# A change to a kernel

A Trainium2 kernel in raw Bass. Each change is traced through the code before it is run; then its result is given, and at the end why.

## The inputs

From the reference program:

~~~python
kernel_name = 'mk_xattn_ffn_d1_seqx_r4_1ac5d1'
~~~

The reference program's inputs, by name, type and shape:

~~~text
x: float32 [8, 256, 512]
ctx_2048: float32 [8, 256, 512]
_lenS2: int32 [8]
L0_xattn_w_q: float32 [512, 512]
L0_xattn_b_q: float32 [512]
L0_xattn_w_k: float32 [512, 512]
L0_xattn_b_k: float32 [512]
L0_xattn_w_v: float32 [512, 512]
L0_xattn_b_v: float32 [512]
L0_xattn_w_k_img: float32 [512, 512]
L0_xattn_b_k_img: float32 [512]
L0_xattn_w_v_img: float32 [512, 512]
L0_xattn_b_v_img: float32 [512]
L0_xattn_w_o: float32 [512, 512]
L0_xattn_b_o: float32 [512]
L0_xattn_g_q: float32 [512]
L0_xattn_g_k: float32 [512]
L0_xattn_g_k_img: float32 [512]
L0_ffn_router_weight: float32 [8, 512]
L0_ffn_router_bias: float32 [8]
L0_ffn_gate_up_proj: float32 [8, 512, 1024]
L0_ffn_gate_up_proj_bias: float32 [8, 1024]
L0_ffn_down_proj: float32 [8, 512, 512]
L0_ffn_down_proj_bias: float32 [8, 512]
~~~

## The kernel

This version passes the check below. Parts that the changes do not touch are left out, as marked.

~~~python
from collections import defaultdict
from contextlib import ExitStack
import numpy as np
import concourse.bass as bass
from concourse import mybir
F32 = mybir.dt.float32
F32R = mybir.dt.float32r
BF16 = mybir.dt.bfloat16
U32 = mybir.dt.uint32
I32 = mybir.dt.int32
ALU = mybir.AluOpType
ACT = mybir.ActivationFunctionType
AX = mybir.AxisListType.X
B = 8
S = 256
D = 512
NH = 16
HD = 32
C = 4
NE = 8
# ... lines 21 to 23 left out
SCALE = 1.0 / float(np.sqrt(np.float32(HD)))
ALPHA = 1.702
LIMIT = 7.0
NT = 24
# ... lines 28 to 137 left out
TURNS = [use for *_, use in sorted([(step(i, "turn"), 0, r, ("x", i, r)) for i in range(1, NT) for r in rows(i)]
                                   + [(step(i, "act"), 1, 0, ("s", i, 0)) for i in range(NT) if KIND[i] == "S"])]
def turned_in(use):
    return 3 if use == ("x", 0, 0) else 4 + TURNS.index(use) % 2
def down_bank(n):
# ... lines 143 to 160 stand in the diff
    "G.first1": 616, "S.blankf": 292, "V.tiles0": 610, "V.tiles1": 618, "V.tiles2": 626, "V.tiles3": 631,
    "V.sum0": 236, "V.sum1": 277, "V.sum2": 329, "V.sum3": 374,
}
END = {
    "G.ol3": 385, "r0": 458, "r1": 499, "A.r0": 445, "A.r1": 517, "V.row0": 446, "V.res0": 443, "V.res1": 458,
    "G.root2_0": 406, "G.root2_1": 473, "V.row1": 489, "router": 499, "V.choose": 524, "A.gap": 527,
    "V.weigh": 527, "rank": 542, "V.place": 556, "S.out0": 430, "S.out1": 477, "G.slots0": 548, "G.first0": 427,
    "G.slots1": 589, "G.first1": 488,
# ... lines 169 to 183 stand in the diff
BY_ACT = {"k0", "k1", "v0", "v1", "m0", "m1", "m2", "m3", "r0", "r1"}
def tiles_at(s, name):
    return () if (s - E0) % 2 else tile_at((s - E0) // 2, name)
def parts_at(s, name, n):
    return sorted((i, m) for m in range(n) for i in tiles_at(s, f"{name}{m}"))
PARTS = defaultdict(list)
for _b in range(B):
    for _n in AT:
# ... lines 192 to 199 stand in the diff
    return sum((name in BY_ACT) == (engine == "act") for _, _, name, _ in USES[k][:n])
class Program:
# ... lines 202 to 204 left out
    def wait_ge(self, semaphore, n):
        if n > self.past.get(id(semaphore), 0):
            self.engine.wait_ge(semaphore, n)
            self.past[id(semaphore)] = n
class Own:
    def __init__(self, program, semaphore):
        self.program = program
        self.semaphore = semaphore
        self.n = 0
    def done(self, instruction):
        instruction.then_inc(self.semaphore, 1)
# ... lines 216 to 222 stand in the diff
        named = {}
        def S_(name):
            if name not in named:
                named[name] = top.enter_context(nc.semaphore(name))
            return named[name]
        def sb(ctx, name, shape, dt=F32, side=None):
            return ctx.enter_context(nc.sbuf_tensor(name, shape, dt, side=side))
        quad = top.enter_context(nc.psum_tensor("quad", [128, 4, 512], F32))
        bank = [quad[:, j, :] for j in range(4)] + [top.enter_context(nc.psum_tensor(f"bank{i}", [128, 512], F32))[:] for i in range(4, 8)]
        def emptied(name, b):
            k, i = place_of(name, b), PLACE[name, b]
            engine = "act" if name in BY_ACT else "dve"
            return S_(f"bank{k}_{engine}"), count(k, engine, i + 1)
        def bank_free(P, name, b):
            i = PLACE[name, b]
            if i:
                P.wait_ge(*emptied(*USES[place_of(name, b)][i - 1][2:]))
# ... lines 240 to 244 left out
        def bank_done(P, k):
            for engine in ("dve", "act"):
                P.wait_ge(S_(f"bank{k}_{engine}"), count(k, engine, len(USES[k])))
# ... lines 248 to 259 left out
        NL2 = cmt[0:2, 58:59]
# ... lines 261 to 287 left out
        br = sb(top, "br", [128, 3 * D], F32R)
# ... lines 289 to 291 left out
        ctx = ExitStack()
        WH = [sb(ctx, f"wh{i}", [128, C * D], F32R) for i in range(3)]
        WL = [sb(ctx, f"wl{i}", [128, C * D], F32R) for i in range(3)]
        cr = sb(ctx, "cr", [128, C * S])
        cth = sb(ctx, "cth", [128, C * S], F32R)
        ctl = sb(ctx, "ctl", [128, C * S], F32R)
# ... lines 298 to 310 stand in the diff
        sel = sb(ctx, "sel", [128, C, 128], F32R)
        st6 = sb(ctx, "st6", [128, 2, 6])
        mv = sb(ctx, "mv", [128, 2, 2])
# ... lines 314 to 320 stand in the diff
            kqh[k].append(sb(ctx, f"{n}h1", [128, C, S], F32R))
            kql[k].append(sb(ctx, f"{n}l1", [128, C, S], F32R))
# ... lines 323 to 332 left out
        xb = [sb(ctx, f"xb{i}", [128, 2, D]) for i in range(2)]
# ... lines 334 to 356 left out
        wraw = [pt[i][:].rearrange("p j n -> p (j n)") for i in range(2)]
        gkr = xb[1][:, 0, :]
# ... lines 359 to 365 stand in the diff
        dump = hr[1][0:1, :]
        UNITS = ("k0", "q0", "k1", "q1", "v0", "v1")
        gbt = br[32:48, :]
# ... lines 369 to 377 left out
        xh = [sb(top, "xh0", [128, C, S], F32R)]
        xl = [sb(top, "xl0", [128, C, S], F32R)]
# ... lines 380 to 383 left out
        xh.append(sb(top, "xh1", [128, C, S], F32R))
        xl.append(sb(top, "xl1", [128, C, S], F32R))
# ... lines 386 to 399 left out
            return 16 * sum(len(rows(j)) for j in range(i % 3, i + 1, 3))
        def half_of(tile, t):
# ... lines 402 to 408 stand in the diff
            P.wait_ge(S_("value"), 4 * (B - 1))
        def over_attention(P):
            over_weights(P)
            P.wait_ge(S_("o_proj"), 2 * B)
        def over(P):
# ... lines 414 to 416 left out
            P.wait_ge(S_("slots"), B)
            for t in range(2):
                P.wait_ge(S_(f"d_ob{t}"), 32 * B // 2)
                P.wait_ge(S_(f"d_sc{t}"), 32 * B)
        def tensor(e):
            P = Program(e)
            def three(o, lh, ll, rh, rl, low, first):
                for c in range(C):
                    P.wait_ge(low, first + c + 1)
                    e.matmul(o, lh[c], rh[c], start=c == 0, stop=False)
                    e.matmul(o, lh[c], rl[c], start=False, stop=False)
                    e.matmul(o, ll[c], rh[c], start=False, stop=False)
            def turn(o, src, n):
# ... lines 430 to 447 stand in the diff
                    P.wait_ge(S_("ctx_lo"), 2 * b + t + 1)
                w = W[name[0]]
                bank_free(P, name, b)
                o = bank[BANK[name]]
                for c in range(C):
                    P.wait_ge(S_("w_lo"), C * w + c + 1)
# ... lines 454 to 468 stand in the diff
                kh, qh = (kqh[i][b % 2] for i in range(2))
                kl, ql = (kql[i][b % 2] for i in range(2))
                P.wait_ge(*emptied("hq1", b))
                quad_free(P, f"peak{g}", b)
                for t in range(2):
                    for m, (l, r) in enumerate(((qh, kh), (qh, kl), (ql, kh))):
# ... lines 475 to 479 left out
            def turn_max(b, g):
                P.wait_ge(S_("peak_out"), 4 * b + g + 1)
                bank_free(P, f"m{g}", b)
                turn(bank[5], mx[:].rearrange("p t n -> p (t n)"), 2).then_inc(S_("m_turned"), 1)
            def probs(b, g):
                kh, qh = (kqh[i][b % 2] for i in range(2))
                kl, ql = (kql[i][b % 2] for i in range(2))
                P.wait_ge(*emptied(f"m{g}", b))
                P.wait_ge(S_("sel_set"), 1)
# ... lines 489 to 499 left out
            def values(b, g):
                v = 4 * b + g
                P.wait_ge(S_("prob"), v + 1)
                P.wait_ge(*emptied("v0", b))
                P.wait_ge(*emptied("v1", b))
# ... lines 505 to 522 left out
            def out_project(b, t):
                lh = [oh_[:, c, t * 128:(t + 1) * 128] for c in range(C)]
                ll = [ol_[:, c, t * 128:(t + 1) * 128] for c in range(C)]
                rh = [WH[3][:, c * D:(c + 1) * D] for c in range(C)]
# ... lines 527 to 533 left out
                e.matmul(o, one2[:], br[:, 2 * D:3 * D], start=False, stop=True).then_inc(S_("o_proj"), 1)
            def turn_rows(b, t):
                P.wait_ge(S_("hr"), 2 * b + t + 1)
                bank_free(P, f"r{t}", b)
                turn(bank[6], hr[t], 4).then_inc(S_("r_turned"), 1)
# ... lines 539 to 570 left out
            def turn_x(i):
                for r in rows(i):
                    P.wait_ge(S_(f"d_xs{i % 3}"), xs_loads(i))
                    turn(turn_bank(("x", i, r)), xs[i % 3][:, r, :], 4).then_inc(S_("x_turned"), 1)
            def bank_of_tile(i, u):
# ... lines 576 to 578 left out
                P.wait_ge(S_("prob"), 4 * B)
# ... lines 580 to 584 left out
            def gate_up(i, m):
                p = i % 2
                k = bank_of_tile(i, m)
                for h in range(2):
                    o = k[:, h * 256:(h + 1) * 256]
                    for c in range(C):
# ... lines 591 to 593 left out
                        ll = wl[p][c // 2][:, off:off + 128]
# ... lines 595 to 598 left out
            def gates_or_ups(i, h):
                p = i % 2
                o = bank_of_tile(i, h)
                for c in range(C):
                    P.wait_ge(S_(f"e_lo{c // 2}"), i + 1)
                    off = (c % 2) * 1024 + h * 512
                    rh = wh[p][c // 2][:, off:off + 512]
# ... lines 606 to 611 left out
                e.matmul(o, oh16[i % 3][:], br[:, h * 512:(h + 1) * 512], start=False, stop=True).then_inc(S_("gate_up"), 1)
            def turn_act(i):
                P.wait_ge(S_("s_act"), SI[i] + 1)
                turn(turn_bank(("s", i, 0)), sgs, 4).then_inc(S_("s_turned"), 1)
            def down(i, r):
# ... lines 617 to 619 left out
                ll = [al[p][:, c, r * 128:(r + 1) * 128] for c in range(C)]
                rh = [wh[p][2][:, c * D:(c + 1) * D] for c in range(C)]
# ... lines 622 to 630 left out
                three(bank[down_bank(n)], lh, ll, rh, rl, low, first)
                P.wait_ge(S_("oh16"), i + 1)
# ... lines 633 to 641 stand in the diff
                for i in range(4):
                    for b in at(s, "h" + UNITS[i]):
# ... lines 644 to 664 left out
                for i in tiles_at(s, "turn"):
# ... lines 666 to 675 left out
        def vector(e):
            P = Program(e)
            own = Own(P, S_("dve_own"))
            e.memset(ones[:], 8.0).then_inc(S_("ones_set"), 1)
# ... lines 680 to 720 stand in the diff
                P.wait_ge(S_("d_tri"), 16)
                e.tensor_copy(tri[:], trir).then_inc(S_("tri_set"), 1)
                P.wait_ge(S_("d_gg"), 16)
                P.wait_ge(S_("d_gk"), 16)
                e.tensor_tensor(gg[:], gg[:], gkr, ALU.mult).then_inc(S_("gg_set"), 1)
            def more_constants():
                own.done(e.tensor_copy(run[:], ERANK))
# ... lines 728 to 734 stand in the diff
                P.wait_ge(*emptied("fold", 0))
                own.done(e.tensor_copy(brh[:, 0:D], brr))
                own.wait()
                e.scalar_tensor_tensor(out=br[0:2, 2 * D:3 * D], in0=brh[:, 0:D].bitcast(F32), scalar=NL2, in1=brr,
                                       op0=ALU.mult, op1=ALU.add).then_inc(S_("bo_set"), 1)
            def bias_table():
                P.wait_ge(S_("d_gb"), 48)
                P.wait_ge(S_("br_clear"), 1)
                P.wait_ge(S_("proj"), 10)
                for h in range(3):
                    own.done(e.tensor_copy(gbt[:, h * D:(h + 1) * D], gbr[h]))
                own.wait()
                for h in range(3):
                    i = e.scalar_tensor_tensor(out=gbt[:, h * D:(h + 1) * D], in0=gbt[:, h * D:(h + 1) * D].bitcast(F32), scalar=NLG, in1=gbr[h],
                                               op0=ALU.mult, op1=ALU.add)
# ... lines 750 to 763 stand in the diff
                P.wait_ge(S_("logit"), 4 * (b - 1))
                e.tensor_tensor(kql[i % 2][b % 2][:, :, t * 128:(t + 1) * 128], bank[6].rearrange("p (c n) -> p c n", c=4),
                                kqh[i % 2][b % 2][:, :, t * 128:(t + 1) * 128].bitcast(F32), ALU.subtract
                                ).then_inc(emptied("h" + UNITS[i], b)[0], 1)
# ... lines 768 to 779 left out
            def divide(b, g):
# ... lines 781 to 783 left out
                own.wait()
                own.done(e.reciprocal(r8[:], den[:].rearrange("p (k n) -> p k n", n=32)[:, :, 0]))
                own.wait()
                own.done(e.transpose(rec[:].rearrange("p (k n) -> p k n", n=32), r8[:].unsqueeze(2).to_broadcast([128, 8, 32])))
                own.wait()
                P.wait_ge(S_("o_lo"), v - 1)
                e.tensor_tensor(of[v % 2][:], bank[7][:, 0:256], rec[:], ALU.mult).then_inc(emptied(f"val{g}", b)[0], 1)
            def residual(b, t):
# ... lines 792 to 794 left out
                e.tensor_tensor(xb[b % 2][:, t, :], bank[BANK[f"o{t}"]], xb[b % 2][:, t, :], ALU.add).then_inc(emptied(f"o{t}", b)[0], 1)
                P.wait_ge(*emptied(f"o{t}", b))
                own.done(e.bn_stats(st6B[:], xb[b % 2][:, t, :]))
                own.wait()
                P.wait_ge(S_("hr"), n - 1)
                e.bn_aggr(mvB[t][:], st6B[:]).then_inc(S_("var2"), 1)
            def norm_rows(b, t):
# ... lines 802 to 807 left out
                own.wait()
                P.wait_ge(S_("gbt"), 1)
                P.wait_ge(S_("d_dump"), 16)
                e.tensor_scalar(hr[t][:, 0:512], xb[b % 2][:, t, :], mvB[t][:, 0:1], rsB[t][:, 0:1], ALU.subtract, ALU.mult).then_inc(S_("hr"), 1)
            def choose(b):
                P.wait_ge(S_("logits"), b + 1)
                P.wait_ge(S_("d_cm"), 16)
                e.tensor_tensor(lg[:].rearrange("p t e -> p (t e)"), bank[place_of("router", b)][:, 0:16], RB, ALU.add).then_inc(emptied("router", b)[0], 1)
                P.wait_ge(*emptied("router", b))
                for t in range(2):
                    own.done(e.max(m8[:, t, :], lg[:, t, :]))
                own.wait()
                P.wait_ge(S_("gap_exp"), b)
                e.tensor_tensor(dd[:], m8[:, :, 1], m8[:, :, 0], ALU.subtract).then_inc(S_("gap"), 1)
                for t in range(2):
                    own.done(e.max_index(ix[:, t, :], m8[:, t, :], lg[:, t, :]))
                own.wait()
                own.done(e.tensor_copy(ixf[:], ix[:]))
                own.wait()
                own.done(e.tensor_tensor(oht[:], IOTA, ixf[:, :, 0:2].unsqueeze(3).to_broadcast([128, 2, 2, NE]), ALU.is_equal))
                own.wait()
                P.wait_ge(S_("ranked"), b)
                e.tensor_tensor(M[:], oht[:, :, 0, :], oht[:, :, 1, :], ALU.add).then_inc(S_("picked"), 1)
            def weigh(b):
# ... lines 832 to 847 left out
            def place(b):
# ... lines 849 to 940 left out
            def split_low(i, part):
# ... lines 942 to 954 left out
                e.tensor_tensor(wl[p][part][:], raw[part][:, 0:GW], wh[p][part][:].bitcast(F32),
                                ALU.subtract).then_inc(S_(f"e_lo{part}"), 1)
            def x_low(i):
                p = i % 2
                for r in rows(i):
                    P.wait_ge(S_("x_hi"), RI[i] + r + 1)
                    k = turned_in(("x", i, r))
                    e.tensor_tensor(xl[p][:, :, r * 128:(r + 1) * 128], bank[k].rearrange("p (c n) -> p c n", c=4),
                                    xh[p][:, :, r * 128:(r + 1) * 128].bitcast(F32), ALU.subtract).then_inc(S_("x_lo"), 1)
# ... lines 964 to 966 left out
                e.tensor_tensor(pw[:, 0:n, :], xs[i % 3][:, 0:n, 512:520], ohE[:, i, :].unsqueeze(1).to_broadcast([128, n, NE]),
                                ALU.mult).then_inc(S_("pw"), 1)
# ... lines 969 to 983 left out
            def activate(n):
# ... lines 985 to 991 left out
                e.tensor_tensor(sg[q][:], up[q][:], sg[q][:], ALU.mult).then_inc(S_("glu"), 1)
            def activate_low(n):
# ... lines 994 to 996 left out
                e.tensor_tensor(al[p][:, m, :], sg[n % 3][:], ah[p][:, m, :].bitcast(F32), ALU.subtract).then_inc(S_("act_lo"), 1)
            def gates(i):
# ... lines 999 to 1002 left out
            def ups(i):
# ... lines 1004 to 1009 left out
                e.tensor_tensor(sgs[:], gus[:, 1, :], sgs[:], ALU.mult).then_inc(S_("s_act"), 1)
            def turned_low(i):
# ... lines 1012 to 1014 left out
                e.tensor_tensor(al[p][:, :, 0:128], bank[k].rearrange("p (c n) -> p c n", c=4),
                                ah[p][:, :, 0:128].bitcast(F32), ALU.subtract).then_inc(S_("s_lo"), 1)
            for s in range(FIRST, LAST):
# ... lines 1018 to 1023 stand in the diff
                    first_constants()
                if s == ONCE["V.gates"]:
                    bias_table()
                if s == ONCE["V.more"]:
# ... lines 1028 to 1038 stand in the diff
                for i in range(4):
                    for b in at(s, "V.l" + UNITS[i]):
# ... lines 1041 to 1080 left out
                    for i in tiles_at(s, f"V.w{part}"):
                        split_low(i, part)
# ... lines 1083 to 1093 stand in the diff
            def context_high(b, t):
                P.wait_ge(S_("d_c"), 16 * (b + 1))
# ... lines 1096 to 1105 stand in the diff
                if u == 2:
                    P.wait_ge(S_("sel_set"), 1)
                P.wait_ge(S_("h_turned"), u - 2)
                e.activation(pf[u % 3][:], bank[BANK[UNITS[i]]], ACT.Copy, scale=sr[i][:, 0:1]).then_inc(emptied(UNITS[i], b)[0], 1)
            def head_high(b, i):
                t = i // 2
                P.wait_ge(S_("h_turned"), 4 * b + i + 1)
                P.wait_ge(S_("logit"), 4 * (b - 1))
                e.activation(kqh[i % 2][b % 2][:, :, t * 128:(t + 1) * 128], bank[6].rearrange("p (c n) -> p c n", c=4),
                             ACT.Copy).then_inc(S_("h_hi"), 1)
            def value_copy(b, t):
                P.wait_ge(S_("proj"), 6 * b + 5 + t)
                P.wait_ge(S_("value"), 4 * (b - 1))
                e.activation(vt[b % 2][:, t * D:(t + 1) * D], bank[BANK[f"v{t}"]], ACT.Copy).then_inc(emptied(f"v{t}", b)[0], 1)
            def max_copy(b, g):
                P.wait_ge(S_("m_turned"), 4 * b + g + 1)
                P.wait_ge(S_("logit"), 4 * b + g - 1)
                e.activation(nm[g % 2][:], bank[5][:, 0:256], ACT.Copy).then_inc(emptied(f"m{g}", b)[0], 1)
            def probs(b, g):
# ... lines 1125 to 1129 left out
                e.activation(pt[v % 2][:].rearrange("p j n -> p (j n)"), quad[:].rearrange("p j n -> p (j n)"), ACT.Exp,
                             scale=SCALE).then_inc(S_("prob"), 1)
            def out_high(b, g):
                v = 4 * b + g
                P.wait_ge(*emptied(f"val{g}", b))
                P.wait_ge(S_("o_proj"), 2 * b)
                P.wait_ge(S_("bo_set"), 1)
                e.activation(oh_[:, g, :], of[v % 2][:], ACT.Copy).then_inc(S_("o_hi"), 1)
            def row_copy(b, t):
# ... lines 1139 to 1141 left out
                e.activation(h2t[t][:], bank[6], ACT.Copy).then_inc(emptied(f"r{t}", b)[0], 1)
            def split_high(i, part):
# ... lines 1144 to 1152 left out
                e.activation(wh[p][part][:], raw[part][:, 0:GW], ACT.Copy).then_inc(S_(f"e_hi{part}"), 1)
            def x_high(i):
                p = i % 2
                for r in rows(i):
# ... lines 1157 to 1159 left out
                    e.activation(xh[p][:, :, r * 128:(r + 1) * 128], bank[k].rearrange("p (c n) -> p c n", c=4),
                                 ACT.Copy).then_inc(S_("x_hi"), 1)
            def up_and_sigmoid(i, m):
# ... lines 1163 to 1167 left out
                e.activation(up[q][:], bank[u % 4][:, 256:512], ACT.Identity, bias=gb[i % 2][:, 4 + m:5 + m]).then_inc(S_("up_in"), 1)
                P.wait_ge(S_("act_lo"), n - 2)
                e.activation(sg[q][:], ga[q][:], ACT.Sigmoid, scale=ALPHA).then_inc(S_("sigm"), 1)
# ... lines 1171 to 1182 left out
            def turned_high(i):
# ... lines 1184 to 1189 left out
                e.activation(ah[p][:, :, 0:128], bank[k].rearrange("p (c n) -> p c n", c=4), ACT.Copy).then_inc(S_("s_hi"), 1)
            def scale_rows(i, r):
# ... lines 1192 to 1195 left out
                e.activation(ys[n % 2][:], bank[down_bank(n)], ACT.Copy, scale=ww[i % 3][:, r:r + 1]).then_inc(S_("scaled"), 1)
            for s in range(FIRST, LAST):
# ... lines 1198 to 1227 left out
                for b in at(s, "A.gap"):
                    P.wait_ge(S_("gap"), b + 1)
# ... lines 1230 to 1246 left out
        def gpsimd(e):
            P = Program(e)
            own = Own(P, S_("pool_own"))
            e.memset(br[:].bitcast(F32), 0.0).then_inc(S_("br_clear"), 1)
            own.done(e.memset(dump, 0.0))
            own.wait()
            e.memset(dump[:, 520:521], float(SKIP)).then_inc(S_("dump_set"), 1)
            P.wait_ge(S_("half_set"), 1)
            def root(dst, var, tmp, eps, exponent, sem):
                own.done(e.tensor_scalar(tmp, var, eps, None, ALU.add))
                own.wait()
                e.tensor_tensor(dst, tmp, exponent, ALU.pow).then_inc(sem, 1)
            def context_low(b, t):
# ... lines 1260 to 1265 stand in the diff
                P.wait_ge(S_("pw"), i - 2)
                if i == 0:
# ... lines 1268 to 1271 left out
                for t in range(2):
                    P.wait_ge(S_(f"d_sf{t}"), 32 * FB)
                    if i >= HEADS:
                        P.wait_ge(S_(f"d_sc{t}"), 32 * B)
# ... lines 1276 to 1287 left out
            def add_rows(i):
                P.wait_ge(S_("ti"), i + 1)
                for t in range(2):
                    P.wait_ge(S_(f"d_ob{t}"), 32 * B // 2)
# ... lines 1292 to 1298 left out
                        bounds_check=T - 1, oob_is_err=False, compute_op=ALU.add).then_inc(S_(f"d_add{n % 2}"), 16)
            for s in range(FIRST, LAST):
# ... lines 1301 to 1309 stand in the diff
                        u = 4 * b + i
                        P.wait_ge(S_("squared"), u + 1)
                        P.wait_ge(*emptied(UNITS[i], b - 1) if b else (S_("squared"), 0))
                        root(sr[i][:], ss[i][:], ms[i][:], RMS_EPS, half[:, 0:1], S_("root"))
                for g in range(4):
                    for b in at(s, f"G.ol{g}"):
# ... lines 1316 to 1318 left out
                        e.tensor_tensor(ol_[:, g, :], of[v % 2][:], oh_[:, g, :].bitcast(F32), ALU.subtract).then_inc(S_("o_lo"), 1)
# ... lines 1320 to 1346 left out
                for part in range(3):
                    for i in tiles_at(s, f"G.w{part}"):
                        fetch_w(i, part)
                for i in tiles_at(s, "G.add"):
                    add_rows(i)
# ... lines 1352 to 1359 stand in the diff
            def load_weight(w):
                if w >= 2:
                    P.wait_ge(S_("w_lo"), C * (w - 1))
                e.dma_start(wraw[w % 2], wqkvo[w]).then_inc(S_(f"d_w{w}"), 16)
            def load_residual(b):
                P.wait_ge(S_(f"d_ob{b % 2}"), 32 * (b // 2))
# ... lines 1366 to 1382 stand in the diff
            e.dma_start(brr, bias[4, 0:2, :]).then_inc(S_("d_bo"), 16)
            e.dma_start(trir, cst[1]).then_inc(S_("d_tri"), 16)
            load_weight(2)
            load_context(1)
            load_x(1)
            load_weight(3)
            e.dma_start(bvr, bvT).then_inc(S_("d_bv"), 16)
            for h in range(3):
                e.dma_start(gbr[h], gb2[:, h * D:(h + 1) * D]).then_inc(S_("d_gb"), 16)
            e.dma_start(rw[:], rwT).then_inc(S_("d_rw"), 16)
# ... lines 1393 to 1398 stand in the diff
                        load_x(b)
                for table, name, n, sem in ((hs, "S.blank", B, "d_blank"), (hf, "S.blankf", PAIRS, "d_blankf")):
                    for b in at(s, name):
                        if b < n:
                            P.wait_ge(S_("w_hi"), 4)
                            for t in range(2):
                                r0 = (2 * b + t) * 128 * NE
# ... lines 1406 to 1409 left out
                for t in range(2):
                    for b in at(s, f"S.out{t}"):
                        P.wait_ge(*emptied(f"o{t}", b))
                        e.dma_start(out[b * S + t * 128:b * S + (t + 1) * 128, :], xb[b % 2][:, t, :]).then_inc(S_(f"d_ob{b % 2}"), 16)
            P.wait_ge(S_("d_add0"), 16 * ((RI[NT] + 1) // 2))
            P.wait_ge(S_("d_add1"), 16 * (RI[NT] // 2))
            for t in range(2):
                P.wait_ge(S_(f"d_ob{t}"), 32 * B // 2)
# ... lines 1418 to 1423 left out
def constants():
    p = np.arange(128)
    cst = np.zeros((2, 128, 128), np.float32)
    cst[0] = np.eye(128)
    cst[1] = 8.0 * (p[:, None] < p[None, :])
    cm = np.zeros((128, 132 + 2 * NT), np.float32)
    cm[:, 0:32] = np.tile(np.arange(8), 4)
# ... lines 1431 to 1441 left out
    cm[:, 132:] = 8 * (p[:, None] + np.repeat(128 * first, 2)[None, :] + np.tile([0, 128], NT)[None, :])
# ... lines 1443 to 1446 left out
def kernel(**inputs):
# ... lines 1448 to 1453 left out
    cst, sel, cm = constants()
    cm[:, 40:56] = np.tile(g[f + "router_bias"], 2)[None, :]
    gu = g[f + "gate_up_proj"].reshape(NE, C, 128, C, 128, 2).transpose(0, 2, 1, 5, 3, 4).reshape(NE * 128, C, 1024)
    dn = g[f + "down_proj"].reshape(NE, C, 128, D).transpose(0, 2, 1, 3).reshape(NE * 128, C * D)
# ... lines 1458 to 1463 stand in the diff
        "in_bias": np.stack([np.broadcast_to(g[a + n], (128, D))
                             for n in ("b_q", "b_k_img", "g_q", "g_k_img", "b_o")]),
        "in_bvT": np.repeat(g[a + "b_v_img"].reshape(C, 128).T.reshape(128, C, 1), 128, 2).reshape(128, C * 128),
        "in_rwT": g[f + "router_weight"].T.reshape(C, 128, NE).transpose(1, 0, 2).reshape(128, C * NE),
        "in_wga": gu[:, 0:2].reshape(NE * 128, GW),
# ... lines 1469 to 1483 left out
~~~

## The check

Each version is built for the chip and then run in the instruction-level simulator with its race detector on. The run must end, and the outputs must be finite and agree with the reference within bounds. A version can fail by a data race, a semaphore race, a deadlock, NaN or inf, wrong values, a read of memory that it has not written, or a refusal by the build. The simulator fills memory that was never written with NaN and refuses most reads of bytes that still belong to an earlier tile. The race detector takes semaphore waits and drains, with what follows from them, as order. Queue order serves between TensorE's matmuls and transposes, except in the row-tile case below; on another engine it does not order a compute instruction's write after an earlier compute instruction's read, whatever the distance. It also counts as data races, when nothing orders them, two engines on one PSUM bank and 32-partition quadrant, reads included; two matmuls from different row tiles of one tiling mode into one bank and quadrant; and two Pool instructions in which different Q7 cores both read or both write the same 16 partitions, the cores being counted from each operand's start partition. A wait on an engine's compute instruction covers its earlier compute instructions. Most reads of SBUF or PSUM bytes last written under another tensor's name are refused, padding included.

## Change 1, to the kernel above

~~~diff
--- before.py
+++ after.py
@@ -143,18 +143,18 @@
     return 7 if n < RI[3] else 6 + n % 2
 PERIOD = 200
 AT = {
-    "x0": -6, "x1": 50, "k0": -12, "q0": 71, "k1": 117, "q1": 128, "v0": 147, "v1": 180, "hk0": 67, "hq0": 125,
+    "k0": -12, "q0": 71, "k1": 117, "q1": 128, "v0": 147, "v1": 180, "hk0": 67, "hq0": 125,
     "hk1": 152, "hq1": 179, "peak0": 186, "peak1": 247, "peak2": 286, "peak3": 338, "m0": 188, "m1": 257,
     "m2": 317, "m3": 352, "prob0": 236, "prob1": 260, "prob2": 320, "prob3": 379, "val0": 257, "val1": 312,
     "val2": 354, "val3": 385, "o0": 444, "o1": 456, "r0": 458, "r1": 519, "router": 557, "rank": 582,
-    "V.stats": -78, "V.hn0": -62, "V.hn1": 32, "V.xl0": 30, "V.xl1": 49, "V.nq0": 90, "V.nq1": 136, "V.lk0": 67,
+    "V.stats": -78, "G.xl0": -80, "G.xl1": -30, "V.aq0": 73, "V.aq1": 129, "S.xt0": -110, "S.xt1": -60, "V.nq0": 90, "V.nq1": 136, "V.lk0": 67,
     "V.lq0": 125, "V.lk1": 144, "V.lq1": 185, "V.max0": 212, "V.max1": 237, "V.max2": 278, "V.max3": 333,
     "V.div0": 262, "V.div1": 303, "V.div2": 350, "V.div3": 413, "V.res0": 436, "V.res1": 475, "V.row0": 451,
-    "V.row1": 492, "V.choose": 556, "V.place": 596, "V.weigh": 563, "A.xh0": 19, "A.xh1": 39, "A.sq_k0": 4,
+    "V.row1": 492, "V.choose": 556, "V.place": 596, "V.weigh": 563, "A.xh0": -90, "A.xh1": -40, "A.sq_k0": 4,
     "A.sq_q0": 107, "A.sq_k1": 131, "A.sq_q1": 147, "A.nk0": 23, "A.nk1": 145, "A.hk0": 65, "A.hq0": 136,
     "A.hk1": 166, "A.hq1": 181, "A.v0": 175, "A.v1": 186, "A.m0": 192, "A.m1": 251, "A.m2": 308, "A.m3": 363,
     "A.exp0": 222, "A.exp1": 276, "A.exp2": 333, "A.exp3": 380, "A.oh0": 260, "A.oh1": 352, "A.oh2": 370,
-    "A.oh3": 402, "A.r0": 452, "A.r1": 511, "A.gap": 579, "G.xroot": -60, "G.root_k0": 36, "G.root_q0": 82,
+    "A.oh3": 402, "A.r0": 452, "A.r1": 511, "A.gap": 579, "G.xroot": -50, "G.root_k0": 36, "G.root_q0": 82,
     "G.root_k1": 106, "G.root_q1": 127, "G.ol0": 260, "G.ol1": 313, "G.ol2": 368, "G.ol3": 425, "G.root2_0": 442,
     "G.root2_1": 497, "S.load": -140, "S.resid": 405, "S.out0": 456, "S.out1": 465, "S.blank": -122, "A.ctx0": -21,
     "G.ctx0": -52, "A.ctx1": -16, "G.ctx1": -18, "G.slots0": 579, "G.first0": 640, "G.slots1": 652,
@@ -169,15 +169,15 @@
 }
 ONCE = {
     "A.w0": -20, "A.w1": 51, "A.w2": 84, "A.w3": 119, "V.w0": -39, "V.rows": 22, "V.first": 84, "V.w1": 64,
-    "V.w2": 94, "V.gates": 353, "V.more": 221, "V.w3": 182, "fold": 170, "experts": 383,
+    "V.w2": 94, "V.gates": 353, "V.more": 221, "V.w3": 182, "fold": 170, "cmean": 20, "V.centre": 21, "experts": 383,
 }
 FIRST = min(list(AT.values()) + list(ONCE.values()))
 def step_of(name, b):
     return PERIOD * b + (END.get(name, AT[name]) if b == B - 1 else AT[name])
 E0 = PERIOD * (B - 1) + ONCE["experts"]
 LAST = max(max(step_of(n, B - 1) for n in AT) + 1, E0 + 2 * ELAST)
-BANK = {"x0": 6, "x1": 6, "k0": 4, "q0": 5, "k1": 4, "q1": 5, "v0": 4, "v1": 5, "hk0": 6, "hq0": 6, "hk1": 6, "hq1": 6,
-        "m0": 5, "val0": 7, "m1": 5, "val1": 7, "m2": 5, "val2": 7, "m3": 5, "val3": 7, "fold": 7,
+BANK = {"k0": 4, "q0": 5, "k1": 4, "q1": 5, "v0": 4, "v1": 5, "hk0": 6, "hq0": 6, "hk1": 6, "hq1": 6,
+        "m0": 5, "val0": 7, "m1": 5, "val1": 7, "m2": 5, "val2": 7, "m3": 5, "val3": 7, "fold": 7, "cmean": 7,
         "o0": 5, "r0": 6, "o1": 4, "r1": 6, "router": 5, "rank": 4}
 def place_of(name, b):
     return 6 if b == B - 1 and name in ("router", "rank") else BANK[name]
@@ -192,8 +192,8 @@
         PARTS[step_of(_n, _b), _n].append(_b)
 def at(s, name):
     return PARTS.get((s, name), ())
-USES = {k: sorted((step_of(n, b), i, n, b) for i, n in enumerate(BANK) if n != "fold" for b in range(B) if place_of(n, b) == k) for k in (4, 5, 6, 7)}
-USES[7] = sorted(USES[7] + [(ONCE["fold"], list(BANK).index("fold"), "fold", 0)])
+USES = {k: sorted((step_of(n, b), i, n, b) for i, n in enumerate(BANK) if n not in ("fold", "cmean") for b in range(B) if place_of(n, b) == k) for k in (4, 5, 6, 7)}
+USES[7] = sorted(USES[7] + [(ONCE[n], list(BANK).index(n), n, 0) for n in ("fold", "cmean")])
 LOGITS = [(n, b) for _, _, n, b in sorted((step_of(n, b), n[4], n, b) for n in AT if n[:4] in ("peak", "prob") for b in range(B))]
 PLACE = {(n, b): i for k in USES for i, (_, _, n, b) in enumerate(USES[k])}
 def count(k, engine, n):
@@ -216,7 +216,7 @@
         self.n += 1
     def wait(self):
         self.program.wait_ge(self.semaphore, self.n)
-def program(nc, x, ctxT, wqkvo, bias, bvT, rwT, wga, wgb, wd, cst, sel4, cm, gb2, out):
+def program(nc, x, xT, ctxT, wqkvo, bias, bvT, rwT, wga, wgb, wd, cst, sel4, cm, gb2, out):
     hs = nc.dram_tensor("hs", (DUMP + 1, RW), F32, kind="Internal").ap()
     hf = nc.dram_tensor("hf", (FR, RW), F32, kind="Internal").ap()
     with ExitStack() as top:
@@ -298,13 +298,14 @@
         hth = sb(ctx, "hth", [128, C, S], F32R)
         htl = sb(ctx, "htl", [128, C, S], F32R)
         xt = sb(ctx, "xt", [128, 2, D])
-        hn = sb(ctx, "hn", [128, D])
+        xr = sb(ctx, "xr", [128, C * 128])
         kqh = [[sb(ctx, f"{n}h0", [128, C, S], F32R)] for n in "kq"]
         kql = [[sb(ctx, f"{n}l0", [128, C, S], F32R)] for n in "kq"]
         vt = [sb(ctx, "vt0", [128, 2 * D])]
         WH.append(sb(ctx, "wh3", [128, C * D], F32R))
         WL.append(sb(ctx, "wl3", [128, C * D], F32R))
         gg = sb(ctx, "gg", [128, D])
+        bq = sb(ctx, "bq", [128, D])
         one2 = sb(ctx, "one2", [128, 128], F32R)
         den = sb(ctx, "den", [128, S])
         r8 = sb(ctx, "r8", [128, 8])
@@ -314,7 +315,7 @@
         ve = sb(ctx, "ve", [128, 2])
         rs = sb(ctx, "rs", [128, 2])
         pf = [sb(ctx, f"pf{i}", [128, D]) for i in range(3)]
-        sqj = [sb(ctx, f"sqj{i}", [128, D], BF16) for i in range(2)]
+        sqj = sb(ctx, "sqj", [128, D], BF16)
         ss = [sb(ctx, f"ss{i}", [128, 1]) for i in range(4)]
         sr = [sb(ctx, f"sr{i}", [128, 1]) for i in range(4)]
         for k, n in enumerate("kq"):
@@ -359,7 +360,8 @@
         bvr = xb[1][:, 1, :]
         gbr = [tile[32:48, 0:512] for tile in (*hr, h2t[0])]
         brr = hr[0][0:2, 0:512]
-        brk = [pf[i][0:2, :] for i in range(2)]
+        brk = pf[0][0:2, :]
+        mean = xb[0][:, 0, 0:128]
         brh = oh_[0:2, 0:4, :].rearrange("p c n -> p (c n)")
         selr = pf[2][:]
         trir = xb[0][:, 1, 0:128]
@@ -402,7 +404,7 @@
             return tile[:].rearrange("p (c n) -> p c n", c=C)[:, :, t * 128:(t + 1) * 128]
         def over_weights(P):
             P.wait_ge(S_("proj"), 6 * B)
-            P.wait_ge(S_("ln_out"), 2 * B)
+            P.wait_ge(S_("ln_var"), B)
             P.wait_ge(S_("d_blank"), 32 * B)
             P.wait_ge(S_("d_blankf"), 32 * PAIRS)
             P.wait_ge(S_("logit"), 4 * (B - 1))
@@ -430,18 +432,20 @@
                 for k in range(n):
                     done = e.transpose(o[:, k * 128:(k + 1) * 128], src[:, k * 128:(k + 1) * 128], ident[:])
                 return done
-            def turn_norm(b, t):
-                P.wait_ge(S_("ln_out"), 2 * b + t + 1)
-                P.wait_ge(S_("d_ident"), 16)
-                bank_free(P, f"x{t}", b)
-                turn(bank[6], hn, 4).then_inc(S_("n_turned"), 1)
+            def column_means():
+                P.wait_ge(S_("d_w1"), 16)
+                P.wait_ge(S_("mean_set"), 1)
+                bank_free(P, "cmean", 0)
+                for c in range(C):
+                    done = e.matmul(bank[7], mean, wraw[1][:, c * D:(c + 1) * D], start=c == 0, stop=c == C - 1)
+                done.then_inc(S_("col_mean"), 1)
             def project(b, i):
                 name = UNITS[i]
                 t = int(name[1])
                 if name[0] == "q":
                     lh = [hth[:, c, t * 128:(t + 1) * 128] for c in range(C)]
                     ll = [htl[:, c, t * 128:(t + 1) * 128] for c in range(C)]
-                    P.wait_ge(*emptied("x1", b))
+                    P.wait_ge(S_("n_lo"), 2 * b + t + 1)
                 else:
                     lh = [cth[:, c * S + t * 128:c * S + (t + 1) * 128] for c in range(C)]
                     ll = [ctl[:, c * S + t * 128:c * S + (t + 1) * 128] for c in range(C)]
@@ -454,15 +458,19 @@
                     rh = WH[w][:, c * D:(c + 1) * D]
                     e.matmul(o, lh[c], rh, start=c == 0, stop=False)
                     e.matmul(o, lh[c], WL[w][:, c * D:(c + 1) * D], start=False, stop=False)
-                    done = e.matmul(o, ll[c], rh, start=False, stop=c == C - 1 and w == 2)
-                if w < 2:
-                    P.wait_ge(S_("br"), 2)
+                    done = e.matmul(o, ll[c], rh, start=False, stop=c == C - 1 and w > 0)
+                if w == 0:
+                    P.wait_ge(S_("br"), 1)
                     P.wait_ge(S_("gbt"), 1 if b > 1 else 0)
-                    done = e.matmul(o, one2[:], br[:, w * D:(w + 1) * D], start=False, stop=True)
+                    done = e.matmul(o, one2[:], br[:, 0:D], start=False, stop=True)
                 done.then_inc(S_("proj"), 1)
             def turn_head(b, i):
                 u = 4 * b + i
-                P.wait_ge(*emptied(UNITS[i], b))
+                if i % 2:
+                    P.wait_ge(S_("q_out"), 2 * b + i // 2 + 1)
+                else:
+                    P.wait_ge(*emptied(UNITS[i], b))
+                P.wait_ge(S_("d_ident"), 16)
                 bank_free(P, "h" + UNITS[i], b)
                 turn(bank[6], pf[u % 3], 4).then_inc(S_("h_turned"), 1)
             def peak(b, g):
@@ -633,9 +641,8 @@
                 P.wait_ge(S_("gbt"), 1)
                 e.matmul(bank[down_bank(n)], oh16[i % 3][:], br[:, 2 * D:3 * D], start=False, stop=True).then_inc(S_("down"), 1)
             for s in range(FIRST, LAST):
-                for t in range(2):
-                    for b in at(s, f"x{t}"):
-                        turn_norm(b, t)
+                if s == ONCE["cmean"]:
+                    column_means()
                 for i in range(6):
                     for b in at(s, UNITS[i]):
                         project(b, i)
@@ -680,41 +687,37 @@
             e.memset(onef[:], 1.0).then_inc(S_("onef_set"), 1)
             e.memset(half[:], -0.5).then_inc(S_("half_set"), 1)
             own.done(e.memset(mx[:], 0.0))
+            e.memset(mean, 1.0 / D).then_inc(S_("mean_set"), 1)
             def norm_stats(b):
                 P.wait_ge(S_("d_x"), 16 * (b + 1))
-                P.wait_ge(S_("ln_out"), 2 * b)
+                P.wait_ge(S_("ln_root"), b)
                 for t in range(2):
                     own.done(e.bn_stats(st6[:, t, :], xt[:, t, :]))
                 own.wait()
                 own.done(e.bn_aggr(mv[:, 0, :], st6[:, 0, :]))
                 e.bn_aggr(mv[:, 1, :], st6[:, 1, :]).then_inc(S_("ln_var"), 1)
-            def norm(b, t):
-                P.wait_ge(S_("ln_root"), b + 1)
-                P.wait_ge(S_("n_turned"), 2 * b + t)
-                own.wait()
-                e.tensor_scalar(hn[:], xt[:, t, :], mv[:, t, 0:1], rs[:, t:t + 1], ALU.subtract, ALU.mult).then_inc(S_("ln_out"), 1)
-            def norm_low(b, t):
-                P.wait_ge(S_("n_hi"), 2 * b + t + 1)
-                e.tensor_tensor(htl[:, :, t * 128:(t + 1) * 128], bank[6].rearrange("p (c n) -> p c n", c=4),
-                                hth[:, :, t * 128:(t + 1) * 128].bitcast(F32), ALU.subtract).then_inc(emptied(f"x{t}", b)[0], 1)
+            def centre():
+                P.wait_ge(S_("col_mean"), 1)
+                for c in range(C):
+                    p = slice(c * D, (c + 1) * D)
+                    e.tensor_tensor(wraw[1][:, p], wraw[1][:, p], bank[7], ALU.subtract
+                                    ).then_inc(S_("centred") if c < C - 1 else emptied("cmean", 0)[0], 1)
             def weight_low(w):
                 for c in range(C):
                     P.wait_ge(S_("w_hi"), C * w + c + 1)
                     p = slice(c * D, (c + 1) * D)
                     e.tensor_tensor(WL[w][:, p], wraw[w % 2][:, p], WH[w][:, p].bitcast(F32), ALU.subtract).then_inc(S_("w_lo"), 1)
             def bias_rows():
-                P.wait_ge(S_("d_br"), 32)
+                P.wait_ge(S_("d_br"), 16)
                 P.wait_ge(S_("d_cm"), 16)
                 own.done(e.memset(one2[:].bitcast(F32), 0.0))
                 own.wait()
                 own.done(e.memset(one2[0:2, :].bitcast(F32), 1.0))
                 P.wait_ge(S_("br_clear"), 1)
-                for n in range(2):
-                    own.done(e.tensor_copy(brh[:, n * D:(n + 1) * D], brk[n]))
-                own.wait()
-                for n in range(2):
-                    e.scalar_tensor_tensor(out=br[0:2, n * D:(n + 1) * D], in0=brh[:, n * D:(n + 1) * D].bitcast(F32), scalar=NL2, in1=brk[n],
-                                           op0=ALU.mult, op1=ALU.add).then_inc(S_("br"), 1)
+                own.done(e.tensor_copy(brh[:, 0:D], brk))
+                own.wait()
+                e.scalar_tensor_tensor(out=br[0:2, 0:D], in0=brh[:, 0:D].bitcast(F32), scalar=NL2, in1=brk,
+                                       op0=ALU.mult, op1=ALU.add).then_inc(S_("br"), 1)
             def first_constants():
                 P.wait_ge(S_("d_sel"), 16)
                 e.tensor_copy(sel[:].rearrange("p c n -> p (c n)"), selr).then_inc(S_("sel_set"), 1)
@@ -728,7 +731,7 @@
                 own.done(e.memset(vb[:, 8:9], 0.0))
                 own.done(e.memset(vend[:, 8:9], 0.0))
                 own.done(e.memset(b9[:, :, 0:1], 1.0))
-                P.wait_ge(S_("br"), 2)
+                P.wait_ge(S_("br"), 1)
                 P.wait_ge(S_("bv_wo"), 1)
                 P.wait_ge(S_("d_bo"), 16)
                 e.tensor_tensor(brr, bank[7][0:2, :], brr, ALU.add).then_inc(emptied("fold", 0)[0], 1)
@@ -750,14 +753,22 @@
                     if h < 2:
                         own.done(i)
                 i.then_inc(S_("gbt"), 1)
+            def query(b, i):
+                u = 4 * b + i
+                t = i // 2
+                P.wait_ge(S_("proj"), 6 * b + i + 1)
+                P.wait_ge(S_("ln_root"), b + 1)
+                P.wait_ge(S_("d_bq"), 16)
+                P.wait_ge(S_("sel_set"), 1)
+                P.wait_ge(S_("h_turned"), u - 2)
+                e.scalar_tensor_tensor(out=pf[u % 3][:], in0=bank[BANK[UNITS[i]]], scalar=rs[:, t:t + 1], in1=bq[:],
+                                       op0=ALU.mult, op1=ALU.add).then_inc(emptied(UNITS[i], b)[0], 1)
             def normalise(b, i):
                 u = 4 * b + i
                 P.wait_ge(S_("root"), u + 1)
                 P.wait_ge(S_("gg_set"), 1)
-                P.wait_ge(S_("sel_set"), 1)
-                P.wait_ge(S_("h_turned"), u - 2)
-                e.scalar_tensor_tensor(out=pf[u % 3][:], in0=bank[BANK[UNITS[i]]], scalar=sr[i][:, 0:1], in1=gg[:],
-                                       op0=ALU.mult, op1=ALU.mult).then_inc(emptied(UNITS[i], b)[0], 1)
+                e.scalar_tensor_tensor(out=pf[u % 3][:], in0=pf[u % 3][:], scalar=sr[i][:, 0:1], in1=gg[:],
+                                       op0=ALU.mult, op1=ALU.mult).then_inc(S_("q_out"), 1)
             def head_low(b, i):
                 t = i // 2
                 P.wait_ge(S_("h_hi"), 4 * b + i + 1)
@@ -1018,6 +1029,8 @@
                 for w in range(4):
                     if s == ONCE[f"V.w{w}"]:
                         weight_low(w)
+                if s == ONCE["V.centre"]:
+                    centre()
                 if s == ONCE["V.rows"]:
                     bias_rows()
                 if s == ONCE["V.first"]:
@@ -1028,11 +1041,9 @@
                     more_constants()
                 for b in at(s, "V.stats"):
                     norm_stats(b)
-                for t in range(2):
-                    for b in at(s, f"V.hn{t}"):
-                        norm(b, t)
-                    for b in at(s, f"V.xl{t}"):
-                        norm_low(b, t)
+                for i in (1, 3):
+                    for b in at(s, "V.a" + UNITS[i]):
+                        query(b, i)
                 for i in (1, 3):
                     for b in at(s, "V.n" + UNITS[i]):
                         normalise(b, i)
@@ -1083,11 +1094,13 @@
         def scalar(e):
             P = Program(e)
             def norm_high(b, t):
-                P.wait_ge(S_("n_turned"), 2 * b + t + 1)
-                P.wait_ge(S_("proj"), 6 * (b - 1) + 4)
-                e.activation(hth[:, :, t * 128:(t + 1) * 128], bank[6].rearrange("p (c n) -> p c n", c=4), ACT.Copy).then_inc(S_("n_hi"), 1)
+                P.wait_ge(S_("d_xt"), 16 * (2 * b + t + 1))
+                P.wait_ge(S_("proj"), 6 * (b - 1) + 2 + 2 * t)
+                e.activation(hth[:, :, t * 128:(t + 1) * 128], xr[:].rearrange("p (c n) -> p c n", c=C), ACT.Copy).then_inc(S_("n_hi"), 1)
             def weight_high(w):
                 for c in range(C):
+                    if w == 1:
+                        P.wait_ge(*((S_("centred"), c + 1) if c < C - 1 else emptied("cmean", 0)))
                     P.wait_ge(S_(f"d_w{w}" if w else f"d_w0{c}"), 16)
                     p = slice(c * D, (c + 1) * D)
                     e.activation(WH[w][:, p], wraw[w % 2][:, p], ACT.Copy).then_inc(S_("w_hi"), 1)
@@ -1096,10 +1109,14 @@
                 P.wait_ge(S_("proj"), 6 * (b - 1) + 5 + t)
                 e.activation(half_of(cth, t), half_of(cr, t), ACT.Copy).then_inc(S_("ctx_hi"), 1)
             def square(b, i):
-                P.wait_ge(S_("proj"), 6 * b + i + 1)
+                u = 4 * b + i
+                if i % 2:
+                    P.wait_ge(*emptied(UNITS[i], b))
+                else:
+                    P.wait_ge(S_("proj"), 6 * b + i + 1)
                 P.wait_ge(S_("root"), 4 * (b - 1) + i + 1)
-                P.wait_ge(S_("squared"), 4 * b + i - 1)
-                e.activation(sqj[i % 2][:], bank[BANK[UNITS[i]]], ACT.Square, scale=float(1.0 / np.sqrt(D)), accum_out=ss[i][:]).then_inc(S_("squared"), 1)
+                P.wait_ge(S_("squared"), u)
+                e.activation(sqj[:], pf[u % 3][:] if i % 2 else bank[BANK[UNITS[i]]], ACT.Square, scale=float(1.0 / np.sqrt(D)), accum_out=ss[i][:]).then_inc(S_("squared"), 1)
             def normalise(b, i):
                 u = 4 * b + i
                 P.wait_ge(S_("root"), u + 1)
@@ -1260,6 +1277,11 @@
                 P.wait_ge(S_("ctx_hi"), 2 * b + t + 1)
                 P.wait_ge(S_("proj"), 6 * (b - 1) + 5 + t)
                 e.tensor_tensor(half_of(ctl, t), half_of(cr, t), half_of(cth, t).bitcast(F32), ALU.subtract).then_inc(S_("ctx_lo"), 1)
+            def norm_low(b, t):
+                P.wait_ge(S_("n_hi"), 2 * b + t + 1)
+                P.wait_ge(S_("proj"), 6 * (b - 1) + 2 + 2 * t)
+                e.tensor_tensor(htl[:, :, t * 128:(t + 1) * 128], xr[:].rearrange("p (c n) -> p c n", c=C),
+                                hth[:, :, t * 128:(t + 1) * 128].bitcast(F32), ALU.subtract).then_inc(S_("n_lo"), 1)
             def fetch_x(i):
                 P.wait_ge(S_("gxf_set" if i < HEADS else "gx_set"), 1)
                 P.wait_ge(S_("x_turned"), RI[max(i - 2, 0)])
@@ -1301,9 +1323,13 @@
                 for t in range(2):
                     for b in at(s, f"G.ctx{t}"):
                         context_low(b, t)
+                for t in range(2):
+                    for b in at(s, f"G.xl{t}"):
+                        norm_low(b, t)
                 for b in at(s, "G.xroot"):
                     P.wait_ge(S_("ln_var"), b + 1)
-                    P.wait_ge(S_("ln_out"), 2 * b)
+                    if b:
+                        P.wait_ge(*emptied("q1", b - 1))
                     root(rs[:], mv[:, :, 1], ve[:], LN_EPS, half[:], S_("ln_root"))
                 for i in range(4):
                     for b in at(s, "G.root_" + UNITS[i]):
@@ -1352,8 +1378,11 @@
         def sync(e):
             P = Program(e)
             def load_x(b):
-                P.wait_ge(S_("ln_out"), 2 * b)
+                P.wait_ge(S_("ln_var"), b)
                 e.dma_start(xt[:], x[b * S:(b + 1) * S, :].rearrange("(t p) d -> p t d", p=128)).then_inc(S_("d_x"), 16)
+            def load_turned(b, t):
+                P.wait_ge(S_("n_lo"), 2 * b + t)
+                e.dma_start(xr[:], xT[2 * b + t]).then_inc(S_("d_xt"), 16)
             def load_context(b):
                 P.wait_ge(S_("ctx_lo"), 2 * b)
                 e.dma_start(cr[:], ctxT[b]).then_inc(S_("d_c"), 16)
@@ -1366,17 +1395,19 @@
                 P.wait_ge(S_("hr"), 2 * b - 2)
                 P.wait_ge(S_("tri_set"), 1)
                 P.wait_ge(S_("gg_set"), 1)
+                P.wait_ge(S_("col_mean"), 1)
                 P.wait_ge(S_("bo_set"), 1)
                 e.dma_start(xb[b % 2][:], x[b * S:(b + 1) * S, :].rearrange("(t p) d -> p t d", p=128)).then_inc(S_(f"d_xb{b % 2}"), 16)
-            load_x(0)
             load_context(0)
             for c in range(C):
                 e.dma_start(wraw[0][:, c * D:(c + 1) * D], wqkvo[0, :, c * D:(c + 1) * D]).then_inc(S_(f"d_w0{c}"), 16)
             e.dma_start(ident[:], cst[0]).then_inc(S_("d_ident"), 16)
             e.dma_start(cmt[:], cm).then_inc(S_("d_cm"), 16)
-            for n in range(2):
-                e.dma_start(brk[n], bias[1 - n, 0:2, :]).then_inc(S_("d_br"), 16)
+            e.dma_start(brk, bias[1, 0:2, :]).then_inc(S_("d_br"), 16)
             load_weight(1)
+            load_turned(0, 0)
+            load_x(0)
+            e.dma_start(bq[:], bias[0]).then_inc(S_("d_bq"), 16)
             e.dma_start(selr, sel4).then_inc(S_("d_sel"), 16)
             e.dma_start(gg[:], bias[2]).then_inc(S_("d_gg"), 16)
             e.dma_start(gkr, bias[3]).then_inc(S_("d_gk"), 16)
@@ -1393,6 +1424,10 @@
             P.wait_ge(S_("dump_set"), 1)
             e.dma_start(hs[DUMP:DUMP + 1, :], dump).then_inc(S_("d_dump"), 16)
             for s in range(FIRST, LAST):
+                for t in range(2):
+                    for b in at(s, f"S.xt{t}"):
+                        if b + t:
+                            load_turned(b, t)
                 for b in at(s, "S.load"):
                     if b >= 2:
                         load_context(b)
@@ -1458,6 +1493,7 @@
     gbias = g[f + "gate_up_proj_bias"].reshape(NE, C, 128, 2).transpose(0, 2, 3, 1).reshape(NE * 128, 8)
     arrays = {
         "in_x": g["x"].reshape(T, D),
+        "in_xT": g["x"].reshape(B, 2, 128, C, 128).transpose(0, 1, 4, 3, 2).reshape(2 * B, 128, C * 128),
         "in_ctxT": g["ctx_2048"].transpose(0, 2, 1).reshape(B, C, 128, S).transpose(0, 2, 1, 3).reshape(B, 128, C * S),
         "in_w": np.stack([g[a + n].T.reshape(C, 128, D).transpose(1, 0, 2).reshape(128, C * D)
                           for n in ("w_k_img", "w_q", "w_v_img", "w_o")]),
~~~

### Trace

1. Hunks in order.
   - `AT`: drops x0, x1, `V.hn*`, `V.xl*`. Adds `"V.aq0": 73`, `"V.aq1": 129`, `G.xl*`, `S.xt*`. Moves `A.xh*` and `G.xroot`.
   - `ONCE`: adds `"cmean": 20` and `"V.centre": 21`. `"V.first": 84` stays.
   - `BANK`, `USES`: cmean is placed in bank 7.
   - `program`: new argument `xT`.
   - Tiles: `hn` goes, `xr` and `bq` come, `sqj` becomes one tile, `brk` becomes one row pair, `mean` lies in `xb[0]`.
   - `over_weights`: waits on `ln_var`.
   - Tensor: `column_means`, `project` with the row bias only for k, `turn_head` waiting on `q_out`.
   - Vector: `mean` memset, `norm_stats`, `centre`, `bias_rows`, `more_constants` count, `query`, in-place `normalise`, and the step loop.
   - Scalar: `norm_high` from `xr`, `weight_high` with `centred`, `square`.
   - Pool: `norm_low`, and the xroot wait.
   - Sync: `load_turned`, order of constant loads, `bq`. Host: `in_xT`.

2. Algebra. `mean` is 1/D, so `bank[7]` holds the column mean of the q weights on all 128 rows. x times (W minus its column mean) equals (x minus its mean) times W. `query` multiplies by `rs` and adds `bq`, loaded from `bias[0]`, which is b_q. The k row bias comes from `bias[1]`, b_k_img. The values agree with the old formula.

3. Bank 7 counts. `USES[7]` sorted begins with cmean (20), then fold (170), then val0 (257). `emptied("cmean", 0)` is `bank7_dve` at 1 and fold is 2. `centre` gives `centred` three increments and `bank7_dve` one. Scalar waits 1, 2, 3 on `centred` for c = 0, 1, 2 and `bank7_dve` 1 for c = 3. Fold's `bank_free` waits for cmean. The counts close.

4. Is `wraw[1]` overwritten early? `load_weight(3)` waits `w_lo >= 8`, the end of `weight_low(1)`, which follows `w_hi`, `centred` and `col_mean`. `mean` in `xb[0]` is protected by `P.wait_ge(S_("col_mean"), 1)` in `load_residual`, and `trir` uses the other half, `xb[0][:, 1, 0:128]`. Closed.

5. `xr`. Each load waits `n_lo >= 2b+t`. That increment follows both `norm_high`, through `n_hi`, and `norm_low`. For `hth` at b = 1, t = 0, the wait is `proj >= 2`, which is q0 of b = 0; for t = 1 it is 4, which is q1. The projection waits `n_lo >= 2b+t+1`. Closed.

6. Could `sr[i]` be overwritten while the q `normalise` of the previous b still reads it? The root still waits `emptied(UNITS[i], b - 1)`, which `query` now increments, and `query` does not read `sr`. But root(b, i) also waits `squared`, and that square waits `emptied(UNITS[i], b)` from query(b, i). That instruction stands in the Vector stream after normalise(b-1, i): step 273 against 90 for i = 1, b = 1. A wait on it covers the earlier one. Closed.

7. `pf` slots. u = 0, 1, 2, 3 use slots 0, 1, 2, 0. Each writer waits `h_turned >= u - 2`. In-place `normalise` waits `root >= u+1`, which follows the square's read. `brk` in `pf[0]` is read before `br` reaches 1, and project k0 waits for that. Closed.

8. `rs` and `ve`. xroot waits `emptied("q1", b-1)`, which covers both earlier queries in the Vector stream. `ve` is guarded through `ln_var`, because `norm_stats(b)` waits `ln_root >= b`. Closed.

9. `selr = pf[2][:]` explains the wait `P.wait_ge(S_("sel_set"), 1)` in `query`. Its move from `normalise` raises a question: where is `sel_set` incremented relative to the new call? The increment is in `first_constants`, on Vector: `e.tensor_copy(sel[:]..., selr).then_inc(S_("sel_set"), 1)`. It is called under `if s == ONCE["V.first"]`, with value 84.

10. The call of `query` for b = 0, i = 1: `at(s, "V.a" + "q0")` uses `step_of("V.aq0", 0) = 200*0 + 73 = 73`. `END` applies only to b = 7. The Vector loop runs s upwards from `FIRST`, so at s = 73 it emits:
    - wait `proj >= 2`
    - wait `ln_root >= 1`
    - wait `d_bq >= 16`
    - wait `sel_set >= 1`

    At s = 84 it emits the copy that increments `sel_set`. Does `Program.wait_ge` drop the wait? It does so only where `n` is not above `self.past`. No printed Vector code before s = 73 waits on `sel_set`, so past is 0 and the wait is emitted.

11. Could another instruction raise `sel_set`? The printed increment is the one in `first_constants`; the other printed uses are waits in Tensor `probs`, Scalar's `u == 2` branch and here. In the old code the Vector wait stood in `normalise` at `V.nq0` = 90, after 84, so it was met by the engine's own earlier copy. The new call at 73 is on the wrong side. For q0 of b = 0 the destination is `pf[1]`, so no data even needs this wait, but the wait is still there.

12. Are the other waits at that point reachable? `proj >= 2` needs q0, whose weights are finished by `V.w1` at 64. `V.lk0` at 67 needs `h_hi >= 1` from `A.hk0` at 65, `h_turned` from hk0 at 67, and `A.nk0` at 23 with the k0 root at Pool step 36. These are all reachable without Vector step 73. `ln_root` needs `G.xroot` at -50 and `V.stats` at -78. Vector therefore arrives at the `sel_set` wait and stays there. Scalar then stops in `square(0, 1)` at `emptied("q0", 0)`, Pool at the q0 root, and Tensor at `turn_head(0, 1)`.

13. Space. `xr` replaces `hn` at the same 2048 bytes per partition. `bq` adds 2048 and `sqj` gives back 1024. The growth is 1024 bytes; the total cannot be formed from the printed lines. The new matmul takes an fp32 `mean` and `wraw` written by fp32 loads; `pt`'s declaration is left out.

14. Weighing. The self-wait of Vector at step 73 on an increment that the same stream emits at step 84 is met on every schedule and during the first batch. The data accesses checked above are ordered. A space refusal is only a small possibility. The expected result is a deadlock.

Verdict before the run: it deadlocks (chance of passing: 3 in 100).

### Result

The version deadlocked.

~~~text
DeadlockException: Deadlock detected!
simulate(): machine quiescent with 34 timeline(s) still parked — deadlock:
  core 0 I-10735: parked on SemWait { wait: SyncWait { sync_type: semaphore, id: 217, ant_name: Some("ctx_hi"), wait_mode: sem_ge_imm, wait_value: Some(1), wait_reg: None }, receive_overhead_ns: 35 }
  core 0 I-12050: parked on SemWait { wait: SyncWait { sync_type: semaphore, id: 101, ant_name: Some("w_lo"), wait_mode: sem_ge_imm, wait_value: Some(4), wait_reg: None }, receive_overhead_ns: 0 }
  core 0 I-53: parked on SemWait { wait: SyncWait { sync_type: semaphore, id: 100, ant_name: Some("ctx_lo"), wait_mode: sem_ge_imm, wait_value: Some(1), wait_reg: None }, receive_overhead_ns: 12 }
  core 0 I-6599: parked on SemWait { wait: SyncWait { sync_type: semaphore, id: 166, ant_name: Some("w_hi"), wait_mode: sem_ge_imm, wait_value: Some(1), wait_reg: None }, receive_overhead_ns: 7 }
[cut]
~~~

## Trying a fix

The cut message shows waits for ctx_hi 1, w_lo 4, ctx_lo 1 and w_hi 1: by the code Pool's `context_low`, Sync's `load_weight(2)`, Tensor's k0 and Vector's `weight_low(0)`. Scalar, not shown, must stand earlier: `A.xh1` at -40 waits `d_xt` 32, but Sync issues that load only in its loop, behind `load_weight(2)`, which needs Scalar's `A.w0` at -20. The `if b + t` line closes this cycle; the (0, 1) load must precede `load_weight(2)`. Two more cycles lie behind: Vector's `V.centre` at 21 waits for `col_mean`, which Tensor makes after k0, and k0 waits for `br` from `V.rows` at 22; and steps 10 and 11's `sel_set`. Centre must follow the rows and the first constants precede `V.aq0`; both data-free moves keep every wait.

~~~diff
--- before.py
+++ after.py
@@ -169,6 +169,6 @@
 }
 ONCE = {
-    "A.w0": -20, "A.w1": 51, "A.w2": 84, "A.w3": 119, "V.w0": -39, "V.rows": 22, "V.first": 84, "V.w1": 64,
-    "V.w2": 94, "V.gates": 353, "V.more": 221, "V.w3": 182, "fold": 170, "cmean": 20, "V.centre": 21, "experts": 383,
+    "A.w0": -20, "A.w1": 51, "A.w2": 84, "A.w3": 119, "V.w0": -39, "V.rows": 22, "V.first": 72, "V.w1": 64,
+    "V.w2": 94, "V.gates": 353, "V.more": 221, "V.w3": 182, "fold": 170, "cmean": 20, "V.centre": 23, "experts": 383,
 }
 FIRST = min(list(AT.values()) + list(ONCE.values()))
@@ -1414,4 +1414,5 @@
             e.dma_start(brr, bias[4, 0:2, :]).then_inc(S_("d_bo"), 16)
             e.dma_start(trir, cst[1]).then_inc(S_("d_tri"), 16)
+            load_turned(0, 1)
             load_weight(2)
             load_context(1)
@@ -1427,5 +1428,5 @@
                 for t in range(2):
                     for b in at(s, f"S.xt{t}"):
-                        if b + t:
+                        if b:
                             load_turned(b, t)
                 for b in at(s, "S.load"):
~~~

The early load needs only `n_lo` 1, from Scalar at -90 and Pool at -80, and the loads before it wait for nothing later. `br` then comes before Vector stops for `col_mean`, and `sel_set` before step 73; its four loads are issued before `load_weight(2)`. Followed through batches 0 and 1, the printed waits close. No count or tile size changes. What remains is a race or a wait in left-out lines, or a value fault that the deadlock hid. Chance of passing: 77 in 100.

The patched version passed the check.

The pass confirms that the three moves together free the program; no hunk ran alone, nor did a chip. The patch cures the cycles. It adds no order for `load_weight(2)`, whose `w_lo` wait already followed both `norm_high` calls of batch 0 in Scalar's order. That Scalar stands at `A.xh1` is inferred from the step table and the waits shown: its line of the message is cut, and the lines of its loop that make the call are left out. Three claims are too strong. "must precede `load_weight(2)`": `A.xh1` after `A.w0`, with the load directly after `load_weight(2)`, also breaks that cycle. "Centre must follow the rows": `cmean` before k0 would also serve. "the first constants precede `V.aq0`": leaving the `sel_set` wait out of `query` would also break that wait, since u = 1 and 3 write other slots than `pf[2]`, and at u = 5 the `h_turned` wait already follows Scalar's own `sel_set` wait at u = 2.

## Why change 1 failed

The deciding rule comes from the code: each program emits its waits in its own order, and Sync's constant loads precede its step loop. Before the change one unconditional `load_x(0)`, first in Sync, fed both halves; no k0 wait stood behind a column mean, and `V.nq0` at 90 followed `V.first`. A chip would hang too; the Trainium skill, in Debugging Trainium Hangs, names unsatisfiable semaphore waits as a cause of hangs.

The trace in hindsight. The outcome was forecast by a cause that is not the reported one. Steps 9 to 11 found a genuine further deadlock by the code, on `sel_set`; in the patched version `V.first` at 72 comes before the query at 73.

Step 12 is false: "These are all reachable" and "Vector therefore arrives at the `sel_set` wait". Vector parks in `weight_low(0)`, at -39. Scalar does not reach `square(0, 1)`, Pool the q0 root, or Tensor `turn_head(0, 1)`.

Step 14 is false: "met on every schedule and during the first batch"; the failing version reaches it on no schedule.

Step 5's "Closed" covered data order and missed the Sync cycle. Steps 3, 4 and 7 checked counts and order of `centre` and `br`, missing their cycle at 21 and 22.

The pass settles the space doubt of step 13: the patch changes no tile.

To carry over. When a change moves loads, stages or waits in per-engine programs, follow the first batch's waits across all engines in true emission order, including what is issued before a step loop, and keep looking for an earlier cycle after finding one.
